# A change to a kernel

A Trainium2 kernel in raw Bass. Each change is traced through the code before it is run; then its result is given, and at the end why.

## The inputs

From the reference program:

~~~python
kernel_name = 'mk_flamingo_gated_d1_seqx_r4_68bb3c'
~~~

The reference program's inputs, by name, type and shape:

~~~text
x: float32 [16, 112, 512]
ctx_512: float32 [16, 375, 128]
g_xattn: float32 [1]
g_ffn: float32 [1]
L0_xattn_Wq: float32 [2048, 512]
L0_xattn_w_kc_q: float32 [16, 128, 384]
L0_xattn_w_kc_kv: float32 [16, 128, 128]
L0_xattn_W_qr: float32 [16, 384, 64]
L0_xattn_W_kr: float32 [16, 128, 64]
L0_xattn_Wo: float32 [512, 2048]
L0_ffn_gate_w: float32 [64, 512]
L0_ffn_gu_w: float32 [64, 256, 512]
L0_ffn_dp_w: float32 [64, 512, 128]
L0_ffn_sh_gate_w: float32 [128, 512]
L0_ffn_sh_up_w: float32 [128, 512]
L0_ffn_sh_down_w: float32 [512, 128]
L0_ffn_sh_gate1_w: float32 [1, 512]
~~~

## The kernel

This version passes the check below. Parts that the changes do not touch are left out, as marked.

~~~python
from contextlib import ExitStack
import numpy as np
import concourse.bass as bass
from concourse import mybir
F32 = mybir.dt.float32
F32R = mybir.dt.float32r
I32 = mybir.dt.int32
U32 = mybir.dt.uint32
ALU = mybir.AluOpType
ACT = mybir.ActivationFunctionType
AX_X = mybir.AxisListType.X
B, S, C = 16, 112, 512
L, D = 375, 128
H, K, Q, R = 16, 128, 384, 64
E, I, TOP = 64, 128, 8
EPS = 1e-5
P = 128
CJ = C // P
QC = 4
QW = Q // QC
LJ, LP = 3, L // 3
GB = 4
NG = B // GB
GT = GB * S
ROWS = H * S
RT = ROWS // P
TR = 96
MT = 3
CAP = TR * MT
STATIC = E * CAP
XW = C + 8
def rope_tables(length, dim):
    inv = (1.0 / np.float32(10000.0) ** (np.arange(0, dim, 2, dtype=np.float32) / np.float32(dim))).astype(np.float32)
    f = (np.arange(length, dtype=np.float32)[:, None] * inv[None, :]).astype(np.float32)
    sin = np.repeat(np.sin(f), 2, axis=-1).astype(np.float32)
    cos = np.repeat(np.cos(f), 2, axis=-1).astype(np.float32)
    return sin, cos
def shape_constants():
    sq, cq = rope_tables(S, Q)
    sk, ck = rope_tables(L, D)
    half = Q // 2
    sr = np.concatenate([-sq[:, :half], sq[:, half:]], axis=1)
    skn = np.concatenate([-sk[:, :D // 2], sk[:, D // 2:]], axis=1)
    qt = lambda a: np.ascontiguousarray(a.T.reshape(QC, QW, S).transpose(1, 0, 2))
    lt = lambda a: np.ascontiguousarray(a.reshape(LJ, LP, D).transpose(1, 0, 2))
    tri = np.triu(np.ones((S, S), np.float32), 1)
    return {
        "c_cos_q": qt(cq), "c_sin_q": qt(sr), "c_cos_k": lt(ck), "c_sin_k": lt(skn),
        "c_ident": np.eye(P, dtype=np.float32),
        "c_before": tri,
        "c_ones": np.ones((S, P), np.float32),
        "c_expert": np.tile(np.arange(E, dtype=np.float32), (S, 1)),
        "c_token": np.ascontiguousarray(np.arange(B * S, dtype=np.int32).reshape(B, S).T),
        "c_batch_token": np.arange(B * S, dtype=np.int32).reshape(B, S),
        "c_behind": np.ascontiguousarray((STATIC + np.arange(B * S * TOP, dtype=np.float32)).reshape(B, S, TOP)
                                         .transpose(1, 0, 2)),
        "c_minus_half": np.full((P, 1), -0.5, np.float32),
        "c_pad": np.concatenate([np.zeros((CAP, C), np.float32),
                                 (B * S + np.arange(CAP, dtype=np.int32)).view(np.float32)[:, None],
                                 np.zeros((CAP, XW - C - 1), np.float32)], axis=1),
        "c_pad_rows": np.zeros((CAP, C), np.float32),
    }
ORDER = (0, 2, 1, 3)
PLACE_OF = {c: i for i, c in enumerate(ORDER)}
NQ = NG * H
NBK = -(-RT // 4)
TB = 4
TURN_LAG, ATTEND_LAG = 4, 2
ALL_LAGS = TURN_LAG + ATTEND_LAG + 1
HALF = GB // 2 * RT + ALL_LAGS
PASSES = [tuple(range(g * GB, (g + 1) * GB)) for g in range(NG - 1)] + [(B - 4, B - 3), (B - 2, B - 1)]
STEPS = ("norm", "turn", "router", "choose", "place", "shared", "scatter low", "scatter high")
SLOTS = (1, 3, 5, 7, 7, 9, 9, 11)
NR = 32
R_LOGIT, R_VALUE, R_SHARED, R_MASK, R_SHIFT, R_RANKED, R_POS, R_BEHIND = 1, 2, 3, 7, 9, 15, 28, 29
NF, NO, NX, NW, NV, NP = 6, 2, 8, 2, 3, 4
NE, NXE = 3, 4
NY = 2 * MT
def between(g, slot):
    if g == 0:
        return []
    return [(step, (g - 1) * GB + i) for i in range(GB) for at, step in zip(SLOTS, STEPS) if 8 * i + at == slot]
def late_step(t):
    n = (t - HALF) // 2
    if t <= HALF or (t - HALF) % 2 == 0 or n >= 2 * len(STEPS):
        return None
    return STEPS[n % len(STEPS)], B - GB + n // len(STEPS)
LATE_LEFT = [(STEPS[n % len(STEPS)], B - GB + n // len(STEPS))
             for n in range((GB * RT + ALL_LAGS - HALF) // 2, 2 * len(STEPS))]
B1, B2 = B - 2, B - 1
END = ([(s, B1, 6) for s in STEPS[:3]] + [(s, B2, 5) for s in STEPS[:2]] + [(s, B1, 6) for s in STEPS[3:6]]
       + [("router in", B2, 5)] + [(s, B1, 6) for s in STEPS[6:]] + [("router out", B2, 5)]
       + [(s, B2, 5) for s in STEPS[3:]])
def scaled_by(n):
    if n % 2 == 0:
        return "act"
    g, t = n // (GB * RT), n % (GB * RT) + 2
    return "dve" if g == NG - 1 and HALF <= t else "pool"
SCALED = {}
for _n in range(B * RT):
    SCALED[_n] = scaled_by(_n), sum(scaled_by(m) == scaled_by(_n) for m in range(_n + 1))
def block_end(blk):
    return min(TB * blk + TB - 1, RT - 1)
def attend_at(t):
    i = t - TURN_LAG - ATTEND_LAG
    if not 0 <= i < GB * RT:
        return None
    b, tile = divmod(i, RT)
    return (b, tile // TB) if tile % TB == TB - 1 or tile == RT - 1 else None
def build(nc, a, out):
    with ExitStack() as ctx:
        def kept(name, shape, dt=F32):
            return ctx.enter_context(nc.sbuf_tensor(name, shape, dt))
        def sem(name):
            return ctx.enter_context(nc.semaphore(name))
        bank = [ctx.enter_context(nc.psum_tensor(f"bank{i}", [P, 512], F32)) for i in range(8)]
        m_dram = nc.dram_tensor("m_dram", [H, QW, QC * D], F32).ap()
        v_dram = nc.dram_tensor("v_dram", [H, D, C], F32).ap()
        xn2_dram = nc.dram_tensor("xn2_dram", [B * S, C], F32).ap()
        rows = nc.dram_tensor("rows", [STATIC + B * S * TOP, XW], F32).ap()
        behind_dram = nc.dram_tensor("behind_dram", [S, B, E], F32).ap()
        cos_q = kept("cos_q", [QW, QC, S])
        sin_q = kept("sin_q", [QW, QC, S])
        cos_k = kept("cos_k", [LP, LJ, D])
        sin_k = kept("sin_k", [LP, LJ, D])
        ident = kept("ident", [P, P])
        before = kept("before", [S, S])
        ones = kept("ones", [S, P])
        expert = kept("expert", [S, E])
        token = kept("token", [S, B], I32)
        slot_behind = kept("slot_behind", [S, B, TOP])
        minus_half = kept("minus_half", [P, 1])
        gates = kept("gates", [P, 2])
        tanh_g = kept("tanh_g", [P, 2])
        token_w = kept("token_w", [P, CJ, E + 1 + 2 * I])
        shared_out = kept("shared_out", [I, C])
        count = kept("count", [S, E])
        rounds = kept("rounds", [1, 1], I32)
        att_ctx = ExitStack()
        def sb(name, shape, dt=F32):
            return att_ctx.enter_context(nc.sbuf_tensor(name, shape, dt))
        wq = [sb(f"wq{i}", [P, CJ, K]) for i in range(NW)]
        wcq = [sb(f"wcq{i}", [K, Q]) for i in range(NW)]
        m_w = [sb(f"m_w{i}", [QW, QC, D]) for i in range(NW)]
        wq_s = [[sb(f"wq_s{i}{p}", [P, CJ, K], F32R) for p in "hl"] for i in range(2)]
        wcq_s = [[sb(f"wcq_s{i}{p}", [K, Q], F32R) for p in "hl"] for i in range(2)]
        v_raw = [sb(f"v_raw{i}", [D, C]) for i in range(NV)]
        v_w = [[sb(f"v_w{i}{p}", [D, C], F32R) for p in "hl"] for i in range(2)]
        xn_t = [sb(f"xn_t{p}", [P, CJ, GB, S], F32R) for p in "hl"]
        x_sb = [sb(f"x_sb{i}", [S, C]) for i in range(NX)]
        kv_raw = sb("kv_raw", [LP, LJ, D])
        kv_tmp = sb("kv_tmp", [LP, LJ, D])
        kv_full = sb("kv_full", [LP, LJ, D])
        kv_r = [[sb(f"kv_r{i}{p}", [LP, LJ, D], F32R) for p in "hl"] for i in range(2)]
        kv_t = [[sb(f"kv_t{i}{p}", [D, L + 1], F32R) for p in "hl"] for i in range(2)]
        row_max = sb("row_max", [P, NP])
        row_sum = sb("row_sum", [P, NP])
        row_inv = sb("row_inv", [P, NP])
        xn1 = sb("xn1", [S, C])
        xn2 = sb("xn2", [S, C])
        xn2_t = sb("xn2_t", [P, CJ, S])
        ln_stats = [sb(f"ln_stats{i}", [S, 16]) for i in range(GB + 1)]
        logit = sb("logit", [S, E + 1])
        left = sb("left", [S, E])
        mask = sb("mask", [S, E])
        rank_sb = sb("rank_sb", [S, E])
        soft = sb("soft", [S, E])
        weight = sb("weight", [S, E])
        behind = sb("behind", [S, E])
        scratch_e = sb("scratch_e", [S, TOP, E])
        top = sb("top", [S, TOP])
        top_i = sb("top_i", [S, TOP], U32)
        pair = sb("pair", [S, 3, TOP])
        pos_i = [sb(f"pos_i{i}", [S, TOP], I32) for i in range(2)]
        place8 = sb("place8", [S, 3, TOP])
        small = sb("small", [S, 8])
        sh_t = sb("sh_t", [S, I])
        sh_v = sb("sh_v", [S, I])
        sh_w = sb("sh_w", [S, I])
        sh_wt = sb("sh_wt", [I, S])
        with ExitStack() as turn_ctx:
            def turn_sb(name, shape, dt=F32):
                return turn_ctx.enter_context(nc.sbuf_tensor(name, shape, dt))
            q_hk = [[turn_sb(f"q_hk{i}{p}", [K, GT], F32R) for p in "hl"] for i in range(2)]
            q_rope = [turn_sb(f"q_rope{i}", [QW, QC, GT]) for i in range(2)]
            q_sin = turn_sb("q_sin", [QW, QC, GT])
        prob = [sb(f"prob{i}", [P, L]) for i in range(NP)]
        prob_t = [[sb(f"prob_t{i}{p}", [LP, LJ, TB * P], F32R) for p in "hl"] for i in range(2)]
        with ExitStack() as fold:
            def fsb(name, shape, dt=F32):
                return fold.enter_context(nc.sbuf_tensor(name, shape, dt))
            wqr = fsb("wqr", [R, H, Q])
            wkr = fsb("wkr", [R, H, D])
            wkv = fsb("wkv", [K, H, D])
            folded = [fsb(f"folded{i}", [P, C]) for i in range(NF)]
            wo = fsb("wo", [K, NO, C])
        x4 = sb("x4", [S, TOP // 2, XW])
        q_t = [sb(f"q_t{p}", [D, GB, H, S], F32R) for p in "hl"]
        def q_rows(part, b, at, width):
            return q_t[part][:, b % GB, :, :].rearrange("d h s -> d (h s)")[:, at:at + width]
        att_ctx.close()
        w_gu = [kept(f"w_gu{i}", [P, CJ, 2 * I]) for i in range(NE)]
        w_dp = [kept(f"w_dp{i}", [I, C]) for i in range(NE)]
        w_gu_s = [[kept(f"w_gu_s{i}{p}", [P, CJ, 2 * I], F32R) for p in "hl"] for i in range(2)]
        w_dp_s = [[kept(f"w_dp_s{i}{p}", [I, C], F32R) for p in "hl"] for i in range(3)]
        x_g = [kept(f"x_g{i}", [TR, MT, XW]) for i in range(NXE)]
        xg_t = [[kept(f"xg_t{i}{p}", [P, CJ, CAP], F32R) for p in "hl"] for i in range(2)]
        e_tanh = [kept(f"e_tanh{i}", [I, CAP]) for i in range(2)]
        e_half = [kept(f"e_half{i}", [I, CAP]) for i in range(2)]
        e_inner = [kept(f"e_inner{i}", [I, CAP]) for i in range(2)]
        e_inner_s = [[kept(f"e_inner_s{i}{p}", [I, CAP], F32R) for p in "hl"] for i in range(2)]
        y_sb = [kept(f"y_sb{i}", [TR, C]) for i in range(NY)]
        total = kept("total", [S, 4])
        l_x = kept("l_x", [S, C])
        l_y = kept("l_y", [S, C])
        l_weight = kept("l_weight", [S, 1])
        l_token = kept("l_token", [S, 1], I32)
        l_xt = kept("l_xt", [P, CJ, S])
        s_first, s_const, s_late, s_zero = sem("s_first"), sem("s_const"), sem("s_late"), sem("s_zero")
        s_tanh, s_pad, s_pad_rows = sem("s_tanh"), sem("s_pad"), sem("s_pad_rows")
        s_fold_qr, s_fold_kv, s_fold = sem("s_fold_qr"), sem("s_fold_kv"), sem("s_fold")
        s_fold_v, s_fold_a = sem("s_fold_v"), sem("s_fold_a")
        s_st = [sem(f"s_fold_st{i}") for i in range(NF)]
        s_wo = [sem(f"s_wo{i}") for i in range(NO)]
        s_x = [sem(f"s_x{i}") for i in range(NX)]
        s_wq_ld = [sem(f"s_wq_ld{i}") for i in range(NW)]
        s_wcq_ld = [sem(f"s_wcq_ld{i}") for i in range(NW)]
        s_mw_ld = [sem(f"s_mw_ld{i}") for i in range(NW)]
        s_vl = [sem(f"s_vl{i}") for i in range(NV)]
        s_kv = sem("s_kv")
        s_bn1, s_rs1, s_nm1 = sem("s_bn1"), sem("s_rs1"), sem("s_nm1")
        s_bn2, s_rs2, s_nm2 = sem("s_bn2"), sem("s_rs2"), sem("s_nm2")
        s_xt, s_xhi, s_xlow = sem("s_xt"), sem("s_xhi"), sem("s_xlow")
        s_wq_hi, s_wq_lo, s_wcq_hi, s_wcq_lo = sem("s_wq_hi"), sem("s_wq_lo"), sem("s_wcq_hi"), sem("s_wcq_lo")
        s_qp, s_hk_hi, s_hk_lo = sem("s_qp"), sem("s_hk_hi"), sem("s_hk_lo")
        s_ql, s_rope, s_radd = sem("s_ql"), sem("s_rope"), sem("s_radd")
        s_qd, s_qd_hi, s_qd_lo = sem("s_qd"), sem("s_qd_hi"), sem("s_qd_lo")
        s_krope, s_kt, s_kt_hi, s_kt_lo = sem("s_krope"), sem("s_kt"), sem("s_kt_hi"), sem("s_kt_lo")
        s_score, s_max, s_exp, s_inv = sem("s_score"), sem("s_max"), sem("s_exp"), sem("s_inv")
        s_scaled = {who: sem(f"s_scaled_{who}") for who in ("act", "pool", "dve")}
        s_pt, s_pt_hi, s_pt_lo = sem("s_pt"), sem("s_pt_hi"), sem("s_pt_lo")
        s_ctx, s_ctx_hi, s_ctx_lo = sem("s_ctx"), sem("s_ctx_hi"), sem("s_ctx_lo")
        s_v_hi, s_v_lo, s_o, s_x2 = sem("s_v_hi"), sem("s_v_lo"), sem("s_o"), sem("s_x2_made")
        s_x2tr, s_x2t, s_sh, s_sh_a, s_route = sem("s_x2tr"), sem("s_x2t"), sem("s_sh"), sem("s_sh_a"), sem("s_route")
        s_xn2_st, s_copies, s_behind_st = sem("s_xn2_st"), sem("s_copies"), sem("s_behind_st")
        s_base_st = [sem(f"s_base_st{i}") for i in range(NX)]
        s_tab, s_high = sem("s_tab"), sem("s_high")
        s_total, s_rounds = sem("s_total"), sem("s_rounds")
        s_ew = [sem(f"s_ew{i}") for i in range(NE)]
        s_ws_a, s_ws_v = sem("s_ws_a"), sem("s_ws_v")
        s_xg = [sem(f"s_xg{i}") for i in range(NXE)]
        s_et, s_et_a, s_et_v = sem("s_et"), sem("s_et_a"), sem("s_et_v")
        s_gu, s_tanh_e, s_inner, s_down = sem("s_gu"), sem("s_tanh_e"), sem("s_inner"), sem("s_down")
        s_y_a, s_y_v = sem("s_y_a"), sem("s_y_v")
        s_add = [sem(f"s_add{i}") for i in range(NY)]
        lp = {n: sem(f"s_loop_{n}") for n in ("load", "turn", "turned", "gu", "tanh", "half", "inner", "down",
                                              "y", "add", "stored")}
        def wait_attention_over(eng):
            eng.wait_ge(s_route, NR * B)
            eng.wait_ge(s_tab, 16 * TOP * B)
            eng.wait_ge(s_behind_st, 16 * B)
            eng.wait_ge(s_xn2_st, 16 * B)
            for i in range(NX):
                eng.wait_ge(s_base_st[i], 16 * (B // NX))
        def wait_adds_over(eng):
            eng.wait_ge(s_rounds, 3)
            for i in range(NY):
                eng.wait_ge(s_add[i], 16 * (E * MT // NY))
        def take(eng, name, value=1):
            eng.wait_ge(lp[name], value)
            eng.sem_clear(lp[name])
        def behind_loop(eng, body):
            n = eng.value_load(rounds[0:1, 0:1], min_val=0, max_val=B * S)
            with eng.If(n > 0):
                with eng.Fori(0, B) as b:
                    with eng.Fori(0, E) as x:
                        body(eng, b, x)
        def sync(sp):
            sp.dma_start(ident[:], a["c_ident"]).then_inc(s_first, 16)
            sp.dma_start(minus_half[:], a["c_minus_half"]).then_inc(s_first, 16)
            def load_x(b):
                if b >= NX:
                    sp.wait_ge(s_base_st[b % NX], 16 * (b // NX))
                sp.dma_start(x_sb[b % NX][:], a["x"][b * S:(b + 1) * S, :]).then_inc(s_x[b % NX], 16)
            def load_wq(n):
                if n < NQ:
                    if n >= NW:
                        sp.wait_ge(s_wq_lo, n - NW + 1)
                    sp.dma_start(wq[n % NW][:], a["w_q"][n % H]).then_inc(s_wq_ld[n % NW], 16)
            def load_wcq(n):
                if n < NQ:
                    if n >= NW:
                        sp.wait_ge(s_wcq_lo, n - NW + 1)
                    sp.dma_start(wcq[n % NW][:], a["w_cq"][n % H]).then_inc(s_wcq_ld[n % NW], 16)
            def load_mw(n):
                if n < NQ:
                    h = n % H
                    if n >= NW:
                        sp.wait_ge(s_qd, n - NW + 1)
                    sp.wait_ge(s_st[h % NF], 16 * (h // NF + 1))
                    sp.dma_start(m_w[n % NW][:], m_dram[h].rearrange("p (c d) -> p c d", d=D)).then_inc(s_mw_ld[n % NW], 16)
            def load_v(n):
                if n < len(PASSES) * H:
                    slot = H + n % H
                    if n >= NV:
                        sp.wait_ge(s_v_lo, n - NV + 1)
                    sp.wait_ge(s_st[slot % NF], 16 * (slot // NF + 1))
                    sp.dma_start(v_raw[n % NV][:], v_dram[n % H]).then_inc(s_vl[n % NV], 16)
            def load_wo(h):
                if h >= NO:
                    sp.wait_ge(s_fold, H + h - NO + 1)
                sp.dma_start(wo[:, h % NO, :], a["w_o"][h]).then_inc(s_wo[h % NO], 16)
            def load_context(b):
                if b:
                    sp.wait_ge(s_krope, 6 * (b - 1) + 3)
                sp.dma_start(kv_raw[:], a["ctx"][b].rearrange("(j p) d -> p j d", p=LP)).then_inc(s_kv, 16)
            def finish(step, b):
                if step == "norm":
                    sp.wait_ge(s_nm2, b + 1)
                    sp.dma_start(xn2_dram[b * S:(b + 1) * S, :], xn2[:]).then_inc(s_xn2_st, 16)
                if step in ("router", "router out"):
                    if b:
                        sp.wait_ge(s_tab, 16 * TOP * b)
                    sp.dma_start(x4[:, :, 0:C], xn2[:].unsqueeze(1).to_broadcast([S, TOP // 2, C])).then_inc(s_copies, 16)
                if step == "shared":
                    sp.wait_ge(s_route, NR * b + R_BEHIND)
                    sp.dma_start(behind_dram[:, b, :], behind[:]).then_inc(s_behind_st, 16)
                    sp.wait_ge(s_route, NR * (b + 1))
                    sp.dma_start(out[b * S:(b + 1) * S, :], x_sb[b % NX][:]).then_inc(s_base_st[b % NX], 16)
            for b in range(GB):
                load_x(b)
            for n in range(NW):
                load_wq(n)
            for n in range(NW):
                load_wcq(n)
            for dst, src in ((cos_q, "c_cos_q"), (sin_q, "c_sin_q"), (cos_k, "c_cos_k"), (sin_k, "c_sin_k")):
                sp.dma_start(dst[:], a[src]).then_inc(s_const, 16)
            for h in range(NO):
                load_wo(h)
            load_wq(NW)
            load_context(0)
            for h in range(H):
                if h % 2:
                    sp.wait_ge(s_fold_v, h // 2 + 1)
                else:
                    sp.wait_ge(s_fold_a, h // 2 + 1)
                sp.dma_start(m_dram[h], folded[h % NF][0:QW, :]).then_inc(s_st[h % NF], 16)
            for n in range(NW):
                load_mw(n)
            for h in range(NO, H):
                load_wo(h)
            for n in range(NV):
                load_v(n)
            sp.dma_start(gates[:, 0:1], a["g_xattn"].partition_broadcast(P)).then_inc(s_late, 16)
            sp.dma_start(gates[:, 1:2], a["g_ffn"].partition_broadcast(P)).then_inc(s_late, 16)
            for dst, src in ((before, "c_before"), (ones, "c_ones"), (expert, "c_expert"), (token, "c_token"),
                             (slot_behind, "c_behind"), (token_w, "token_w"), (shared_out, "shared_out")):
                sp.dma_start(dst[:], a[src]).then_inc(s_late, 16)
            sp.dma_start(out[B * S:, :], a["c_pad_rows"]).then_inc(s_zero, 16)
            def passes(p):
                for h in range(H):
                    load_v(p * H + h + NV)
            def pad_rows(x):
                sp.dma_start(rows[x * CAP:(x + 1) * CAP, :], a["c_pad"]).then_inc(s_pad_rows, 16)
            for g in range(NG):
                for h in range(H + 2):
                    if h < H:
                        if g * H + h + 1 < NQ:
                            load_wq(g * H + h + 1 + NW)
                        load_wcq(g * H + h + NW)
                        if g == 0:
                            pad_rows(2 * h)
                            pad_rows(2 * h + 1)
                    for step, b in between(g, 2 * h):
                        finish(step, b)
                    if h >= 2:
                        load_mw(g * H + h - 2 + NW)
                    for step, b in between(g, 2 * h + 1):
                        finish(step, b)
                for t in range(GB * RT + ALL_LAGS):
                    if g == NG - 1 and t == HALF:
                        passes(NG - 1)
                    if g == NG - 1 and late_step(t):
                        finish(*late_step(t))
                    if t < GB * RT:
                        b, i = g * GB + t // RT, t % RT
                        if i == 0 and b + GB < B:
                            load_x(b + GB)
                        if g == 0 and t < E - 2 * H:
                            pad_rows(2 * H + t)
                        if i == 7 and b + 1 < B:
                            load_context(b + 1)
                passes(g if g < NG - 1 else NG)
            def load_expert(x):
                if x >= NE:
                    sp.wait_ge(s_ws_v, 2 * (x - NE + 1))
                sp.dma_start(w_gu[x % NE][:], a["w_gu"][x]).then_inc(s_ew[x % NE], 16)
                sp.dma_start(w_dp[x % NE][:], a["w_dp"][x]).then_inc(s_ew[x % NE], 16)
            def load_rows(x):
                if x >= NXE:
                    for i in range(MT):
                        n = (x - NXE) * MT + i
                        sp.wait_ge(s_add[n % NY], 16 * (n // NY + 1))
                sp.dma_start(x_g[x % NXE][:], rows[x * CAP:(x + 1) * CAP, :].rearrange("(t p) w -> p t w", p=TR))\
                    .then_inc(s_xg[x % NXE], 16)
            sp.wait_ge(s_qp, NQ)
# ... lines 407 to 425 left out
            def body(eng, b, x):
                eng.dma_start(w_gu[0][:], a["w_gu"][bass.ds(x, 1)].rearrange("one p j i -> p (one j) i"))\
                   .then_inc(lp["load"], 16)
                eng.dma_start(w_dp[0][:], a["w_dp"][bass.ds(x, 1)].rearrange("one i c -> i (one c)"))\
                   .then_inc(lp["load"], 16)
                eng.dma_start(l_x[:], xn2_dram.rearrange("(b s) c -> b s c", s=S)[bass.ds(b, 1)]
                              .rearrange("one s c -> s (one c)")).then_inc(lp["load"], 16)
                eng.dma_start(l_weight[:], behind_dram[:, bass.ds(b, 1), bass.ds(x, 1)].rearrange("s one w -> s (one w)"),
                              allow_slow_non_contiguous=True)\
                   .then_inc(lp["load"], 16)
                eng.dma_start(l_token[:], a["c_batch_token"][bass.ds(b, 1)].rearrange("one s -> s one"))\
                   .then_inc(lp["load"], 16)
                take(eng, "stored")
            behind_loop(sp, body)
        def tensor(pe):
            def products(out_ap, weights, moving, first, last):
                (wh, wl), (mh, ml) = weights, moving
                pe.matmul(out_ap, wh, mh, start=first, stop=False)
                pe.matmul(out_ap, wh, ml, start=False, stop=False)
                return pe.matmul(out_ap, wl, mh, start=False, stop=last)
            def turn_x(b):
                pe.wait_ge(s_nm1, b + 1)
                if 0 < b < GB:
                    pe.wait_ge(s_xlow, b)
                if b >= GB:
                    pe.wait_ge(s_kt_lo, b - GB + 1)
                    if b % GB == 0 and b > GB:
                        pe.wait_ge(s_route, NR * (b - GB))
                for j in range(CJ):
                    m = pe.transpose(bank[7][:, j * S:(j + 1) * S], xn1[:, j * P:(j + 1) * P], ident[0:S, 0:S])
                m.then_inc(s_xt, 1)
# ... lines 457 to 487 left out
            def latent(g, h):
                n = g * H + h
                pe.wait_ge(s_wcq_lo, n + 1)
                pe.wait_ge(s_hk_lo, n + 1)
                if h == 0 and g:
                    pe.wait_ge(s_pt_lo, g * GB * RT)
                    pe.wait_ge(s_x2, g * GB)
                for i, c in enumerate(ORDER):
                    if h:
                        pe.wait_ge(s_rope, 8 * (n - 1) + 2 * (i + 1))
                    products(bank[1 + c][0:QW, 0:GT], [w[:, c * QW:(c + 1) * QW] for w in wcq_s[n % 2]],
                             [x[:] for x in q_hk[h % 2]], True, True).then_inc(s_ql, 1)
            def to_context(g, h):
                n = g * H + h
                pe.wait_ge(s_mw_ld[n % NW], 16 * (n // NW + 1))
                if h:
                    pe.wait_ge(s_qd_lo, n)
                for i, c in enumerate(ORDER):
                    pe.wait_ge(s_radd, QC * n + i + 1)
                    m = pe.matmul(bank[5][:, 0:GT], m_w[n % NW][:, c, :], q_rope[h % 2][:, c, :],
                                  start=(i == 0), stop=(i == QC - 1))
                m.then_inc(s_qd, 1)
            def score_tile(g, b, t):
                n = b * RT + t
                if t == 0:
                    pe.wait_ge(s_kt_lo, b + 1)
                    if b % GB == 0:
                        pe.wait_ge(s_qd_lo, (g + 1) * H)
                if n >= 3:
                    pe.wait_ge(s_exp, n - 2)
                products(bank[n % 3][:, 0:L + 1], [q_rows(p, b, t * P, P) for p in range(2)],
                         [k[:] for k in kv_t[b % 2]], True, True).then_inc(s_score, 1)
# ... lines 520 to 563 left out
            def router_in(b, bk):
                pe.wait_ge(s_x2t, b + 1)
                if b == B - GB:
                    pe.wait_ge(s_kt_lo, B)
                for j in range(CJ):
                    m = pe.matmul(bank[bk][0:S, 0:E + 1 + 2 * I], xn2_t[:, j, :], token_w[:, j, :],
                                  start=(j == 0), stop=(j == CJ - 1))
                m.then_inc(s_sh, 1)
# ... lines 572 to 666 left out
            def turn(x):
                pe.wait_ge(s_xg[x % NXE], 16 * (x // NXE + 1))
                for i in range(MT):
                    n = x * MT + i
                    if n >= 3:
                        pe.wait_ge(s_et_v, n - 2)
                    for j in range(CJ):
                        m = pe.transpose(bank[n % 3][:, j * TR:(j + 1) * TR], x_g[x % NXE][:, i, j * P:(j + 1) * P],
                                         ident[0:TR, 0:TR])
                    m.then_inc(s_et, 1)
            def inner(x):
                pe.wait_ge(s_ws_v, 2 * (x + 1))
                pe.wait_ge(s_et_v, MT * (x + 1))
                if x:
                    pe.wait_ge(s_inner, 4 * (x - 1) + 2)
                for bk, at in ((3, 0), (4, I)):
                    for j in range(CJ):
                        m = products(bank[bk][:, 0:CAP], [w[:, j, at:at + I] for w in w_gu_s[x % 2]],
                                     [t[:, j, :] for t in xg_t[x % 2]], j == 0, j == CJ - 1)
                m.then_inc(s_gu, 1)
            def down(x):
                pe.wait_ge(s_inner, 4 * (x + 1))
                for i in range(MT):
                    n = x * MT + i
                    if x and i % 2:
                        pe.wait_ge(s_y_v, x)
                    elif x:
                        pe.wait_ge(s_y_a, 2 * (x - 1) + i // 2 + 1)
                    products(bank[5 + i][0:TR, :], [w[:, i * TR:(i + 1) * TR] for w in e_inner_s[x % 2]],
                             [w[:] for w in w_dp_s[x % 3]], True, True).then_inc(s_down, 1)
            turn(0)
# ... lines 698 to 705 left out
            def body(eng, b, x):
                take(eng, "load", 80)
                for j in range(CJ):
                    m = eng.transpose(bank[0][:, j * S:(j + 1) * S], l_x[:, j * P:(j + 1) * P], ident[0:S, 0:S])
                m.then_inc(lp["turn"], 1)
                take(eng, "turned")
                for bk, at in ((2, 0), (3, I)):
                    for j in range(CJ):
                        m = eng.matmul(bank[bk][:, 0:S], w_gu[0][:, j, at:at + I], l_xt[:, j, :],
                                       start=(j == 0), stop=(j == CJ - 1))
                m.then_inc(lp["gu"], 1)
                take(eng, "inner")
                eng.matmul(bank[6][0:S, :], e_inner[0][:, 0:S], w_dp[0][:], start=True, stop=True).then_inc(lp["down"], 1)
            behind_loop(pe, body)
        def vector(dve):
            def stats_x(b):
                dve.wait_ge(s_x[b % NX], 16 * (b // NX + 1))
                if b > GB:
                    dve.wait_ge(s_nm1, b)
                st = ln_stats[min(b, GB)]
                dve.bn_stats(st[:, 0:6], x_sb[b % NX][:]).then_inc(s_bn1, 1)
                dve.wait_ge(s_bn1, 2 * b + 1)
                dve.bn_aggr(st[:, 6:8], st[:, 0:6]).then_inc(s_bn1, 1)
            def norm_x(b):
                st = ln_stats[min(b, GB)]
                if b:
                    dve.wait_ge(s_xt, b)
                dve.wait_ge(s_rs1, 2 * (b + 1))
                dve.tensor_scalar(xn1[:], x_sb[b % NX][:], st[:, 6:7], st[:, 0:1], ALU.subtract, ALU.mult)\
                   .then_inc(s_nm1, 1)
            def turn_x(b):
                dve.wait_ge(s_xhi, b + 1)
                dve.tensor_tensor(xn_t[1][:, :, b % GB, :], bank[7][:, 0:CJ * S].rearrange("p (j s) -> p j s", j=CJ),
                                  xn_t[0][:, :, b % GB, :], ALU.subtract).then_inc(s_xlow, 1)
            def rope_context(b):
# ... lines 741 to 750 left out
                dve.wait_ge(s_krope, 6 * b + 3)
                dve.tensor_tensor(kv_full[:], kv_full[:], kv_tmp[:], ALU.add).then_inc(s_krope, 1)
                dve.wait_ge(s_krope, 6 * b + 4)
                if b >= 2:
# ... lines 755 to 758 left out
            def turn_context(b):
                high, low = kv_t[b % 2]
                dve.wait_ge(s_kt_hi, b + 1)
                dve.tensor_tensor(low[:, 0:L], bank[7][:, 0:L], high[:, 0:L], ALU.subtract).then_inc(s_kt_lo, 1)
            def split_wcq(n):
                high, low = wcq_s[n % 2]
                dve.wait_ge(s_wcq_hi, n + 1)
                dve.tensor_tensor(low[:], wcq[n % NW][:], high[:], ALU.subtract).then_inc(s_wcq_lo, 1)
            def project(n):
                high, low = q_hk[n % 2]
                dve.wait_ge(s_hk_hi, n + 1)
                dve.tensor_tensor(low[:], bank[0][:, 0:GT], high[:], ALU.subtract).then_inc(s_hk_lo, 1)
# ... lines 771 to 783 left out
            def to_context(n):
                h = n % H
                dve.wait_ge(s_qd_hi, n + 1)
                dve.tensor_tensor(q_t[1][:, :, h, :], bank[5][:, 0:GT].rearrange("p (b s) -> p b s", b=GB),
                                  q_t[0][:, :, h, :], ALU.subtract).then_inc(s_qd_lo, 1)
            def score_tile(n):
                i = n % NP
                dve.wait_ge(s_score, n + 1)
                if n >= NP:
                    dve.wait_ge(s_exp, n - NP + 1)
                dve.tensor_reduce(row_max[:, i:i + 1], bank[n % 3][:, 0:L], AX_X, ALU.max, negate=True).then_inc(s_max, 1)
            def reciprocals(n):
                i = n % NP
                dve.wait_ge(s_exp, n + 1)
                if n >= NP:
                    who, value = SCALED[n - NP]
                    dve.wait_ge(s_scaled[who], value)
                dve.reciprocal(row_inv[:, i:i + 1], row_sum[:, i:i + 1]).then_inc(s_inv, 1)
            def normalise(n):
                i = n % NP
                if SCALED[n][0] == "dve":
                    dve.wait_ge(s_inv, n + 1)
                    dve.tensor_scalar(prob[i][:], prob[i][:], row_inv[:, i:i + 1], None, ALU.mult)\
                       .then_inc(s_scaled["dve"], 1)
            def split_low(b, t):
                n = b * RT + t
                high, low = (p[:, :, (t % TB) * P:(t % TB + 1) * P] for p in prob_t[(b * NBK + t // TB) % 2])
                dve.wait_ge(s_pt_hi, n + 1)
                dve.tensor_tensor(low, bank[3 + n % 2][0:LP, 0:LJ * P].rearrange("p (j r) -> p j r", j=LJ), high,
                                  ALU.subtract).then_inc(s_pt_lo, 1)
            def keep_context(b, blk):
                n, width = b * NBK + blk, min(TB, RT - TB * blk) * P
                dve.wait_ge(s_ctx_hi, n + 1)
                dve.tensor_tensor(q_rows(1, b, blk * TB * P, width), bank[5 + n % 2][:, 0:width],
                                  q_rows(0, b, blk * TB * P, width), ALU.subtract).then_inc(s_ctx_lo, 1)
            def project_out(p):
# ... lines 820 to 824 left out
                for b in PASSES[p]:
                    x, st = x_sb[b % NX], ln_stats[b % GB]
                    dve.wait_ge(s_o, (p + 1) * H)
                    if b == 0:
                        dve.wait_ge(s_tanh, 1)
                    dve.scalar_tensor_tensor(x[:], bank[4 + b % GB][0:S, :], tanh_g[0:S, 0:1], x[:], ALU.mult, ALU.add)\
                       .then_inc(s_x2, 1)
                    dve.wait_ge(s_x2, b + 1)
# ... lines 833 to 837 left out
            def router_out(b, bk):
                at = NR * b
                gate, up = (bank[bk][0:S, E + 1 + i * I:E + 1 + (i + 1) * I] for i in range(2))
                dve.wait_ge(s_sh_a, 5 * b + 2)
                if b:
                    dve.wait_ge(s_route, at)
                dve.tensor_copy(logit[:], bank[bk][0:S, 0:E + 1]).then_inc(s_route, 1)
                dve.scalar_tensor_tensor(sh_v[:], sh_t[:], 1.0, gate, ALU.add, ALU.mult).then_inc(s_route, 1)
                dve.wait_ge(s_route, at + R_VALUE)
                dve.scalar_tensor_tensor(sh_w[:], sh_v[:], 0.5, up, ALU.mult, ALU.mult).then_inc(s_route, 1)
# ... lines 848 to 871 left out
            def place(b):
                at = NR * b
                dve.wait_ge(s_sh, 4 * b + 2)
                dve.tensor_copy(rank_sb[:], bank[7][0:S, 0:E]).then_inc(s_route, 1)
                dve.tensor_tensor(count[:], count[:], mask[:], ALU.add).then_inc(s_route, 1)
                dve.wait_ge(s_route, at + R_RANKED)
                for k in range(TOP):
                    dve.scalar_tensor_tensor(scratch_e[:, k, :], expert[:], pair[:, 0, k:k + 1], rank_sb[:], ALU.is_equal,
                                             ALU.mult, accum_out=pair[:, 2, k:k + 1]).then_inc(s_route, 1)
                dve.wait_ge(s_route, at + 24)
                dve.scalar_tensor_tensor(place8[:, 0, :], pair[:, 0, :], float(CAP), pair[:, 2, :], ALU.mult, ALU.add)\
                   .then_inc(s_route, 1)
                dve.wait_ge(s_route, at + 25)
# ... lines 885 to 888 left out
                dve.wait_ge(s_route, at + 27)
                dve.tensor_tensor(pos_i[b % 2][:], place8[:, 0, :], place8[:, 2, :], ALU.add).then_inc(s_route, 1)
                if b:
                    dve.wait_ge(s_behind_st, 16 * b)
                dve.scalar_tensor_tensor(behind[:], rank_sb[:], float(CAP), weight[:], ALU.is_ge, ALU.mult)\
                   .then_inc(s_route, 1)
            def finish(step, b, bk):
# ... lines 896 to 915 left out
                if step == "shared":
                    dve.wait_ge(s_sh, 4 * (b + 1))
                    dve.tensor_scalar(small[:, 1:2], small[:, 0:1], 1.0, 0.5, ALU.add, ALU.mult).then_inc(s_route, 1)
                    dve.wait_ge(s_route, at + R_BEHIND + 1)
                    dve.tensor_tensor(small[:, 2:3], small[:, 1:2], tanh_g[0:S, 1:2], ALU.mult).then_inc(s_route, 1)
                    dve.wait_ge(s_route, at + R_BEHIND + 2)
                    dve.scalar_tensor_tensor(x_sb[b % NX][:], bank[bk][0:S, :], small[:, 2:3], x_sb[b % NX][:],
                                             ALU.mult, ALU.add).then_inc(s_route, 1)
            dve.wait_ge(s_first, 32)
            for part in (*kv_t[0], *kv_t[1]):
# ... lines 926 to 1002 left out
            dve.wait_ge(s_rounds, 1)
            dve.tensor_scalar(total[:, 1:2], total[:, 0:1], float(-CAP), 0.0, ALU.add, ALU.max).then_inc(s_rounds, 1)
            dve.wait_ge(s_rounds, 2)
            dve.tensor_copy(rounds[:], total[0:1, 1:2]).then_inc(s_rounds, 1)
            def turn(x):
                high, low = xg_t[x % 2]
                for i in range(MT):
                    n = x * MT + i
                    dve.wait_ge(s_et_a, n + 1)
                    dve.tensor_tensor(low[:, :, i * TR:(i + 1) * TR],
                                      bank[n % 3][:, 0:CJ * TR].rearrange("p (j t) -> p j t", j=CJ),
                                      high[:, :, i * TR:(i + 1) * TR], ALU.subtract).then_inc(s_et_v, 1)
            def split_expert(x):
                high, low = w_gu_s[x % 2]
                dve.wait_ge(s_ws_a, 2 * x + 1)
                dve.tensor_tensor(low[:], w_gu[x % NE][:], high[:], ALU.subtract).then_inc(s_ws_v, 1)
                high, low = w_dp_s[x % 3]
                dve.wait_ge(s_ws_a, 2 * x + 2)
                dve.tensor_tensor(low[:], w_dp[x % NE][:], high[:], ALU.subtract).then_inc(s_ws_v, 1)
            def inner(x):
                i = x % 2
                high, low = e_inner_s[i]
                dve.wait_ge(s_tanh_e, x + 1)
                dve.scalar_tensor_tensor(e_half[i][:], e_tanh[i][:], 1.0, bank[3][:, 0:CAP], ALU.add, ALU.mult)\
                   .then_inc(s_inner, 1)
                dve.wait_ge(s_inner, 4 * x + 1)
# ... lines 1029 to 1036 left out
            def down(x):
                n = x * MT + 1
                dve.wait_ge(s_down, n + 1)
                if n >= NY:
                    dve.wait_ge(s_add[n % NY], 16 * (n // NY))
                dve.tensor_scalar(y_sb[n % NY][:], bank[6][0:TR, :], x_g[x % NXE][:, 1, C + 1:C + 2], None, ALU.mult)\
                   .then_inc(s_y_v, 1)
            turn(0)
# ... lines 1045 to 1054 left out
            def body(eng, b, x):
                take(eng, "tanh")
                eng.scalar_tensor_tensor(e_half[0][:, 0:S], e_tanh[0][:, 0:S], 1.0, bank[2][:, 0:S], ALU.add, ALU.mult)\
                   .then_inc(lp["half"], 1)
                take(eng, "half")
                eng.scalar_tensor_tensor(e_inner[0][:, 0:S], e_half[0][:, 0:S], 0.5, bank[3][:, 0:S], ALU.mult, ALU.mult)\
                   .then_inc(lp["inner"], 1)
            behind_loop(dve, body)
        def scalar(act):
            def turn_x(b):
                act.wait_ge(s_xt, b + 1)
                if b >= GB:
                    act.wait_ge(s_qp, b // GB * H)
                act.activation(xn_t[0][:, :, b % GB, :], bank[7][:, 0:CJ * S].rearrange("p (j s) -> p j s", j=CJ),
                               ACT.Copy).then_inc(s_xhi, 1)
            def turn_context(b):
                act.wait_ge(s_kt, b + 1)
                if b >= 2:
                    act.wait_ge(s_score, RT * (b - 1))
                act.activation(kv_t[b % 2][0][:, 0:L], bank[7][:, 0:L], ACT.Copy).then_inc(s_kt_hi, 1)
            def split_wq(n):
                if n < NQ:
                    act.wait_ge(s_wq_ld[n % NW], 16 * (n // NW + 1))
                    if n >= 2:
                        act.wait_ge(s_qp, n - 1)
                    act.activation(wq_s[n % 2][0][:], wq[n % NW][:], ACT.Copy).then_inc(s_wq_hi, 1)
            def split_wcq(n):
                act.wait_ge(s_wcq_ld[n % NW], 16 * (n // NW + 1))
                if n >= 2:
                    act.wait_ge(s_ql, QC * (n - 1))
                act.activation(wcq_s[n % 2][0][:], wcq[n % NW][:], ACT.Copy).then_inc(s_wcq_hi, 1)
            def project(n):
                act.wait_ge(s_qp, n + 1)
                if n >= 2:
                    act.wait_ge(s_ql, QC * (n - 1))
                act.activation(q_hk[n % 2][0][:], bank[0][:, 0:GT], ACT.Copy).then_inc(s_hk_hi, 1)
            def to_context(n):
                g, h = divmod(n, H)
                act.wait_ge(s_qd, n + 1)
                if h == 0 and g:
                    act.wait_ge(s_o, g * H)
                if n == 0:
                    for i in range(NF):
                        act.wait_ge(s_st[i], 16 * len(range(i, 2 * H, NF)))
                act.activation(q_t[0][:, :, h, :], bank[5][:, 0:GT].rearrange("p (b s) -> p b s", b=GB), ACT.Copy)\
                   .then_inc(s_qd_hi, 1)
            def exponentials(n):
                i = n % NP
                act.wait_ge(s_max, n + 1)
                if n >= NP:
                    act.wait_ge(s_pt, n - NP + 1)
                    act.wait_ge(s_inv, n - NP + 1)
                act.activation(prob[i][:], bank[n % 3][:, 0:L], ACT.Exp, bias=row_max[:, i:i + 1],
                               accum_out=row_sum[:, i:i + 1]).then_inc(s_exp, 1)
            def normalise(n):
                i = n % NP
                if SCALED[n][0] == "act":
                    act.wait_ge(s_inv, n + 1)
                    act.activation(prob[i][:], prob[i][:], ACT.Copy, scale=row_inv[:, i:i + 1])\
                       .then_inc(s_scaled["act"], 1)
            def split_high(b, t):
                n, blk = b * RT + t, b * NBK + t // TB
                act.wait_ge(s_pt, n + 1)
                if blk >= 2:
                    act.wait_ge(s_ctx, blk - 1)
                act.activation(prob_t[blk % 2][0][:, :, (t % TB) * P:(t % TB + 1) * P],
                               bank[3 + n % 2][0:LP, 0:LJ * P].rearrange("p (j r) -> p j r", j=LJ), ACT.Copy)\
                   .then_inc(s_pt_hi, 1)
            def keep_context(b, blk):
                n, width = b * NBK + blk, min(TB, RT - TB * blk) * P
                act.wait_ge(s_ctx, n + 1)
                act.activation(q_rows(0, b, blk * TB * P, width), bank[5 + n % 2][:, 0:width], ACT.Copy)\
                   .then_inc(s_ctx_hi, 1)
            def project_out(p):
                for h in range(H):
                    n = p * H + h
                    act.wait_ge(s_vl[n % NV], 16 * (n // NV + 1))
                    if n >= 2:
                        act.wait_ge(s_o, n - 1)
                    act.activation(v_w[n % 2][0][:], v_raw[n % NV][:], ACT.Copy).then_inc(s_v_hi, 1)
            def router_out(b, bk):
                act.wait_ge(s_sh, 4 * b + 1)
                if b:
                    act.wait_ge(s_route, NR * b)
                act.activation(sh_t[:], bank[bk][0:S, E + 1:E + 1 + I], ACT.Tanh, scale=0.5).then_inc(s_sh_a, 1)
                act.activation(small[:, 0:1], bank[bk][0:S, E:E + 1], ACT.Tanh, scale=0.5).then_inc(s_sh_a, 1)
# ... lines 1141 to 1219 left out
                finish(step, b, bk)
            wait_attention_over(act)
            def turn(x):
                for i in range(MT):
                    n = x * MT + i
                    act.wait_ge(s_et, n + 1)
                    if x >= 2:
                        act.wait_ge(s_gu, x - 1)
                    act.activation(xg_t[x % 2][0][:, :, i * TR:(i + 1) * TR],
                                   bank[n % 3][:, 0:CJ * TR].rearrange("p (j t) -> p j t", j=CJ), ACT.Copy)\
                       .then_inc(s_et_a, 1)
            def split_expert(x):
                act.wait_ge(s_ew[x % NE], 32 * (x // NE + 1))
                if x >= 2:
                    act.wait_ge(s_gu, x - 1)
                act.activation(w_gu_s[x % 2][0][:], w_gu[x % NE][:], ACT.Copy).then_inc(s_ws_a, 1)
                if x >= 3:
                    act.wait_ge(s_down, MT * (x - 2))
                act.activation(w_dp_s[x % 3][0][:], w_dp[x % NE][:], ACT.Copy).then_inc(s_ws_a, 1)
            def inner(x):
                act.wait_ge(s_gu, x + 1)
                if x >= 2:
                    act.wait_ge(s_inner, 4 * (x - 1))
                act.activation(e_tanh[x % 2][:], bank[3][:, 0:CAP], ACT.Tanh, scale=0.5).then_inc(s_tanh_e, 1)
            def down(x):
                for i in (0, 2):
                    n = x * MT + i
                    act.wait_ge(s_down, n + 1)
                    if n >= NY:
                        act.wait_ge(s_add[n % NY], 16 * (n // NY))
                    act.activation(y_sb[n % NY][:], bank[5 + i][0:TR, :], ACT.Copy,
                                   scale=x_g[x % NXE][:, i, C + 1:C + 2]).then_inc(s_y_a, 1)
            turn(0)
            split_expert(0)
            for x in range(E + 1):
                if x + 1 < E:
                    turn(x + 1)
                    split_expert(x + 1)
                if x < E:
                    inner(x)
                if x >= 1:
                    down(x - 1)
            wait_adds_over(act)
            def body(eng, b, x):
                take(eng, "turn")
                eng.activation(l_xt[:], bank[0][:, 0:CJ * S].rearrange("p (j t) -> p j t", j=CJ), ACT.Copy)\
                   .then_inc(lp["turned"], 1)
                take(eng, "gu")
                eng.activation(e_tanh[0][:, 0:S], bank[2][:, 0:S], ACT.Tanh, scale=0.5).then_inc(lp["tanh"], 1)
                take(eng, "down")
                eng.activation(l_y[:], bank[6][0:S, :], ACT.Copy, scale=l_weight[:]).then_inc(lp["y"], 1)
            behind_loop(act, body)
        def gpsimd(pool):
            def spread(st, s_bn, s_rs, b):
                pool.wait_ge(s_bn, 2 * (b + 1))
                pool.tensor_scalar(st[:, 0:1], st[:, 7:8], EPS, None, ALU.add).then_inc(s_rs, 1)
                pool.wait_ge(s_rs, 2 * b + 1)
                pool.tensor_tensor(st[:, 0:1], st[:, 0:1], minus_half[0:S, :], ALU.pow).then_inc(s_rs, 1)
            def split_wq(n):
                if n < NQ:
                    high, low = wq_s[n % 2]
                    pool.wait_ge(s_wq_hi, n + 1)
                    pool.tensor_tensor(low[:], wq[n % NW][:], high[:], ALU.subtract).then_inc(s_wq_lo, 1)
            def latent(n):
                o = q_rope[n % 2]
                for i, c in enumerate(ORDER):
                    pool.wait_ge(s_rope, 8 * n + (4 if i < 2 else 8))
                    pool.tensor_tensor(o[:, c, :], o[:, c, :], q_sin[:, c, :], ALU.add).then_inc(s_radd, 1)
            def normalise(n):
                i = n % NP
                if SCALED[n][0] == "pool":
                    pool.wait_ge(s_inv, n + 1)
                    pool.tensor_scalar(prob[i][:], prob[i][:], row_inv[:, i:i + 1], None, ALU.mult)\
                        .then_inc(s_scaled["pool"], 1)
            def project_out(p):
                for b in PASSES[p]:
                    spread(ln_stats[b % GB], s_bn2, s_rs2, b)
            def finish(step, b):
                half = {"scatter low": range(TOP // 2), "scatter high": range(TOP // 2, TOP)}.get(step, ())
                for k in half:
                    if k == 0:
                        pool.wait_ge(s_route, NR * b + R_POS)
                        pool.wait_ge(s_copies, 16 * (b + 1))
                        pool.wait_ge(s_pad_rows, 16 * E)
                        pool.wait_ge(s_pad, 6)
                    if k == TOP // 2:
                        pool.wait_ge(s_high, b + 1)
                    pool.indirect_dma_start(rows, bass.IndirectOffsetOnAxis(ap=pos_i[b % 2][:, k:k + 1], axis=0),
                                            x4[:, k % (TOP // 2), :], None).then_inc(s_tab, 16)
            pool.wait_ge(s_first, 32)
            for b in range(GB):
                spread(ln_stats[b], s_bn1, s_rs1, b)
            split_wq(0)
            for g in range(NG):
                for h in range(H + 2):
                    if h < H:
                        split_wq(g * H + h + 1)
                    if 1 <= h <= H:
                        latent(g * H + h - 1)
                    for step, b in between(g, 2 * h):
                        finish(step, b)
                    for step, b in between(g, 2 * h + 1):
                        finish(step, b)
                for t in range(GB * RT + ALL_LAGS):
                    if g == NG - 1 and t == HALF:
                        project_out(NG - 1)
                    if g == NG - 1 and late_step(t):
                        finish(*late_step(t))
                    if 0 <= t - 2 < GB * RT:
                        normalise(g * GB * RT + t - 2)
                    if t < GB * RT:
                        b, i = g * GB + t // RT, t % RT
                        if i == 2 and b + GB < B:
                            spread(ln_stats[GB], s_bn1, s_rs1, b + GB)
                project_out(g if g < NG - 1 else NG)
            for step, b in LATE_LEFT:
                finish(step, b)
            for step, b, _ in END:
                finish(step, b)
            wait_attention_over(pool)
            def add(x):
                if x:
                    for n in range((x - 1) * MT, x * MT):
                        pool.wait_ge(s_add[n % NY], 16 * (n // NY + 1))
                else:
                    pool.wait_ge(s_zero, 16)
                for i in range(MT):
                    n = x * MT + i
                    if i % 2:
                        pool.wait_ge(s_y_v, x + 1)
                    else:
                        pool.wait_ge(s_y_a, 2 * x + i // 2 + 1)
                    pool.indirect_dma_start(out, bass.IndirectOffsetOnAxis(
                        ap=x_g[x % NXE][:, i, C:C + 1].bitcast(I32), axis=0), y_sb[n % NY][:], None, compute_op=ALU.add).then_inc(s_add[n % NY], 16)
            for x in range(E):
                add(x)
            wait_adds_over(pool)
            def body(eng, b, x):
                take(eng, "y")
                eng.indirect_dma_start(out, bass.IndirectOffsetOnAxis(ap=l_token[:], axis=0), l_y[:], None,
                                       compute_op=ALU.add).then_inc(lp["add"], 16)
                take(eng, "add", 16)
                eng.nop().then_inc(lp["stored"], 1)
            behind_loop(pool, body)
        block = ctx.enter_context(nc.Block())
        block.sync(sync)
        block.tensor(tensor)
        block.vector(vector)
        block.scalar(scalar)
        block.gpsimd(gpsimd)
def lay_out(x, ctx_512, g_xattn, g_ffn, L0_xattn_Wq, L0_xattn_w_kc_q, L0_xattn_w_kc_kv, L0_xattn_W_qr, L0_xattn_W_kr,
            L0_xattn_Wo, L0_ffn_gate_w, L0_ffn_gu_w, L0_ffn_dp_w, L0_ffn_sh_gate_w, L0_ffn_sh_up_w, L0_ffn_sh_down_w,
            L0_ffn_sh_gate1_w):
    cut = lambda w: np.asarray(w).T.reshape(CJ, P, -1).transpose(1, 0, 2)
    arrays = {
        "x": np.asarray(x).reshape(B * S, C),
        "ctx": np.asarray(ctx_512),
        "g_xattn": np.asarray(g_xattn), "g_ffn": np.asarray(g_ffn),
        "w_q": np.asarray(L0_xattn_Wq).reshape(H, K, CJ, P).transpose(0, 3, 2, 1),
        "w_cq": np.asarray(L0_xattn_w_kc_q),
        "w_qr": np.asarray(L0_xattn_W_qr).transpose(2, 0, 1),
        "w_kr": np.asarray(L0_xattn_W_kr).transpose(2, 0, 1),
        "w_kv": np.asarray(L0_xattn_w_kc_kv).transpose(1, 0, 2),
        "w_o": np.asarray(L0_xattn_Wo).reshape(C, H, K).transpose(1, 2, 0),
        "token_w": cut(np.concatenate([np.asarray(w) for w in (L0_ffn_gate_w, L0_ffn_sh_gate1_w, L0_ffn_sh_gate_w,
                                                               L0_ffn_sh_up_w)])),
        "shared_out": np.asarray(L0_ffn_sh_down_w).T,
        "w_gu": np.asarray(L0_ffn_gu_w).reshape(E, 2 * I, CJ, P).transpose(0, 3, 2, 1),
        "w_dp": np.asarray(L0_ffn_dp_w).transpose(0, 2, 1),
    }
    arrays.update(shape_constants())
    return {k: np.ascontiguousarray(v) for k, v in arrays.items()}
def kernel(**inputs):
    import concourse.bacc as _bacc
    from concourse.bass_utils import run_bass_kernel_spmd as _run
    nc = _bacc.Bacc("TRN2", target_bir_lowering=False, num_devices=1)
    arrays = lay_out(**inputs)
    aps = {n: nc.dram_tensor(f"in_{n}", v.shape, mybir.dt.from_np(v.dtype), kind="ExternalInput").ap()
           for n, v in arrays.items()}
    out = nc.dram_tensor("out", [B * S + CAP, C], F32, kind="ExternalOutput").ap()
    build(nc, aps, out)
    r = _run(nc, [{f"in_{n}": v for n, v in arrays.items()}], core_ids=[0])
    return np.asarray(r.results[0]["out"])[:B * S].reshape(B, S, C)
~~~

## The check

Each version is built for the chip and then run in the instruction-level simulator with its race detector on. The run must end, and the outputs must be finite and agree with the reference within bounds. A version can fail by a data race, a semaphore race, a deadlock, NaN or inf, wrong values, a read of memory that it has not written, or a refusal by the build. The simulator fills memory that was never written with NaN and refuses most reads of bytes that still belong to an earlier tile. The race detector takes semaphore waits and drains, with what follows from them, as order. Queue order serves between TensorE's matmuls and transposes, except in the row-tile case below; on another engine it does not order a compute instruction's write after an earlier compute instruction's read, whatever the distance. It also counts as data races, when nothing orders them, two engines on one PSUM bank and 32-partition quadrant, reads included; two matmuls from different row tiles of one tiling mode into one bank and quadrant; and two Pool instructions in which different Q7 cores both read or both write the same 16 partitions, the cores being counted from each operand's start partition. A wait on an engine's compute instruction covers its earlier compute instructions. Most reads of SBUF or PSUM bytes last written under another tensor's name are refused, padding included.

## Change 1, to the kernel above

~~~diff
--- before.py
+++ after.py
@@ -24,7 +24,7 @@
 GT = GB * S
 ROWS = H * S
 RT = ROWS // P
-TR = 96
+TR = 64
 MT = 3
 CAP = TR * MT
 STATIC = E * CAP
~~~

### Trace

1. The diff has one hunk: `TR` goes from 96 to 64.
   - `CAP = TR * MT` goes from 288 to 192, and `STATIC = E * CAP` from 18432 to 12288.
   - It resizes `c_pad`, `c_pad_rows`, `c_behind`, `rows`, `out`, `x_g`, `xg_t`, `e_tanh`, `e_half`, `e_inner`, `e_inner_s` and `y_sb`. Banks 0-7 are used at new widths. No semaphore count contains `TR` or `CAP`.

2. Shapes. `load_rows` takes 192 rows with `"(t p) w -> p t w", p=TR`, so t = 3 = `MT`. For x = 0 the rows are 0:192, for x = 31 they are 5952:6144, and for x = 63 they are 12096:12288, which ends at `STATIC`. `c_pad` is [192, 520] and matches each `pad_rows` destination. Its indices are 1792 to 1983, and `out` has 1984 rows. All of these stay in bounds.

3. Does TensorE accept the new sizes? `turn` transposes [64,128] with `ident[0:64, 0:64]` into columns j*64, so the last chunk is 192:256 of a 512-column bank. `inner` writes 192 columns into banks 3 and 4. `down` takes stationary slices 0:64, 64:128 and 128:192 and writes `bank[5 + i][0:64, :]`. All outputs start at partition 0. The transposes contract over 64 rows and always start at partition 0, so no second row tile enters their banks. Bank reuse is held by `pe.wait_ge(s_et_v, n - 2)`: n = 3 waits for 1, n = 100 for 98, n = 191 for 189.

4. Space: every resized SBUF buffer shrinks or keeps its per-partition bytes, and no buffer grows. The loop body slices `e_tanh[0][:, 0:S]` at 112, inside 192.

5. Does every token still find a row? There are 1792*8 = 14336 choices over 64 experts, a mean of 224, above 192. Some expert must overflow, so `total - CAP` is positive and `behind_loop` runs its 16*64 = 1024 trips. At 288 that path may never have run. The printed part of `place` gives `expert*CAP + rank`; the redirection of ranks at or above `CAP` is in left-out lines. The largest possible row is 12288 + 14335 = 26623, exact in fp32 and inside `rows`.

6. Are overflow choices computed exactly once? The static experts read only rows below 12288. `behind` is `(rank_sb >= CAP) * weight`, saved in `behind_dram` for all b. In the loop `l_y` is bank 6 times `l_weight`, which is zero for choices kept statically. `(tanh+1)*gate`, then `*0.5*up`, is the gated product again. Each scatter uses 112 different tokens, so no index repeats within one DMA.

7. Is the loop ordered? First trip: SP's five loads bring `load` to 80; PE takes it, transposes and raises `turn`. ACT raises `turned`, PE raises `gu`, ACT raises `tanh`. DVE raises and takes `half`, then raises `inner`. PE raises `down`, ACT raises `y`, Pool scatters, takes `add` at 16 and raises `stored`. SP takes that before the next loads. Trip 500 and trip 1023 repeat the chain, and one trip is in flight at a time.

8. Clears: could the next `load` increments meet PE's old clear? PE clears before the transpose whose `turn` leads to `stored`, and SP loads only after `stored`. The clears of `turn`, `gu` and `down` precede ACT increments, that of `inner` a PE increment, and that of `y` Pool's `stored`. The clear of `add` precedes the `nop`. The `nop` raises `stored` after a wait on the DMA's full 16, so it is not standing in for DMA completion. The Trainium skill on DMA says accumulates on the same bytes need the earlier semaphore; `take(eng, "add", 16)` supplies that.

9. Entry to the loop: `wait_adds_over` covers all 192 scatters, `s_add` reaching 16*32 on each of six semaphores, and `rounds`. Scatters depend on `y_sb`, `down`, `inner` and the transposed rows, so the banks and `e_*` buffers are free. It is printed for ACT and Pool; SP's counterpart is in left-out lines. The loaded `n` is at most 1792 - 192 = 1600, under `max_val=B * S`.

10. Weighing: static sizes close. The riskiest new access is the overflow loop's repeated accumulate into `out`, closed by `take(eng, "add", 16)` and then `take(eng, "stored")`. Residual risk lies in left-out placement lines and in the length of 1024 serial trips. The forecast is a pass.

Verdict before the run: it passes the check (chance of passing: 80 in 100).

### Result

The version deadlocked.

~~~text
DeadlockException: Deadlock detected!
simulate(): machine quiescent with 5 timeline(s) still parked — deadlock:
  The program has branches, so an instruction said to be still to come may never run.
  Core 0: PL is stuck at I-25947 (DMACopy, kernel.py:1359): it waits for descriptor-ring space: Sem234 is 0 and must be >= 1088.
  Core 0: ACT is stuck at I-23497 (ISA, kernel.py:271): s_loop_turn (Sem226) is 0 and must be >= 1. PE I-12065 (Matmult, kernel.py:709) adds 1 on each pass of its loop, and PE is stuck in that loop at I-12061.
  Core 0: DVE is stuck at I-18778 (ISA, kernel.py:271): s_loop_tanh (Sem229) is 0 and must be >= 1. ACT I-23501 (Activation, kernel.py:1268) adds 1 on each pass of its loop, and ACT is stuck in that loop at I-23497.
  Core 0: PE is stuck at I-12061 (ISA, kernel.py:271): s_loop_load (Sem225) is 0 and must be >= 80. SP I-1537 (DMACopy, kernel.py:427) adds 16 on each pass of its loop, and SP is stuck in that loop at I-1561; 4 more instructions would add to it.
  Core 0: SP is stuck at I-1561 (ISA, kernel.py:271): s_loop_stored (Sem235) is 0 and must be >= 1. PL I-25949 (ISA, kernel.py:271) adds 1 on each pass of its loop, and PL is stuck in that loop at I-25947.
~~~

## Trying a fix

The wait that stops Pool is for descriptor-ring space: Sem234 is 0 and must be >= 1088. In the order of `lp`, with `load` at Sem225, Sem234 is `s_loop_add`. The value is 16*68, the total after 68 scatters, but `take(eng, "add", 16)` clears it on every trip, so it never passes 16. Once a scatter needs that space, Pool parks; SP lacks `stored`, and PE, ACT and DVE wait along the chain. With `CAP` at 192, overflow is certain and opens the long loop, so step 7's repetition to trip 1023 fails. A repair must keep cleared completions off Pool's ring. Batch b's tokens are consecutive rows, so SP can load those rows, Pool add `l_y`, and SP store them. No other printed Pool DMA semaphore is cleared.

~~~diff
--- before.py
+++ after.py
@@ -52,5 +52,4 @@
         "c_expert": np.tile(np.arange(E, dtype=np.float32), (S, 1)),
         "c_token": np.ascontiguousarray(np.arange(B * S, dtype=np.int32).reshape(B, S).T),
-        "c_batch_token": np.arange(B * S, dtype=np.int32).reshape(B, S),
         "c_behind": np.ascontiguousarray((STATIC + np.arange(B * S * TOP, dtype=np.float32)).reshape(B, S, TOP)
                                          .transpose(1, 0, 2)),
@@ -215,5 +214,5 @@
         l_y = kept("l_y", [S, C])
         l_weight = kept("l_weight", [S, 1])
-        l_token = kept("l_token", [S, 1], I32)
+        l_out = kept("l_out", [S, C])
         l_xt = kept("l_xt", [P, CJ, S])
         s_first, s_const, s_late, s_zero = sem("s_first"), sem("s_const"), sem("s_late"), sem("s_zero")
@@ -434,7 +433,11 @@
                               allow_slow_non_contiguous=True)\
                    .then_inc(lp["load"], 16)
-                eng.dma_start(l_token[:], a["c_batch_token"][bass.ds(b, 1)].rearrange("one s -> s one"))\
-                   .then_inc(lp["load"], 16)
-                take(eng, "stored")
+                out_rows = out[0:B * S, :].rearrange("(b s) c -> b s c", s=S)[bass.ds(b, 1)]\
+                    .rearrange("one s c -> s (one c)")
+                eng.dma_start(l_out[:], out_rows).then_inc(lp["load"], 16)
+                take(eng, "add")
+                eng.dma_start(out_rows, l_y[:]).then_inc(lp["stored"], 16)
+                take(eng, "stored", 16)
+            wait_adds_over(sp)
             behind_loop(sp, body)
         def tensor(pe):
@@ -1357,8 +1360,5 @@
             def body(eng, b, x):
                 take(eng, "y")
-                eng.indirect_dma_start(out, bass.IndirectOffsetOnAxis(ap=l_token[:], axis=0), l_y[:], None,
-                                       compute_op=ALU.add).then_inc(lp["add"], 16)
-                take(eng, "add", 16)
-                eng.nop().then_inc(lp["stored"], 1)
+                eng.tensor_tensor(l_y[:], l_y[:], l_out[:], ALU.add).then_inc(lp["add"], 1)
             behind_loop(pool, body)
         block = ctx.enter_context(nc.Block())
~~~

Pool issues no DMA in the loop, so no ring space hangs on a cleared count. `load` still reaches 80; SP takes Pool's `add`, stores, and takes `stored` at 16 before it reads `out` again. `wait_adds_over(sp)` puts the first read after the static scatters. `l_out` needs 2048 bytes per partition, less than the 6144 by which `xg_t` shrank. The risks are the store to a register-held row offset and the left-out placement code. A pass is likely. Chance of passing: 80 in 100.

The patched version passed the check.

The pass confirms that the loop ends and the outputs agree once Pool issues no DMA there; the patched version was not run on a chip. It cures the fault and keeps `TR` at 64. It gives up the accumulating scatter for a load, an add and a store, which is safe because one trip is in flight at a time. `wait_adds_over(sp)` was not tested alone and may repeat a left-out wait. The patch takes the scatter and its cleared count away together. Here the part that the clear plays rests on the message and the printed `take`.

## Why change 1 failed

The rule comes from the message, since the printed kernel writes no such wait: the ring accounting expects a running total of completed scatters, so a Pool DMA's semaphore must not be cleared by `sem_clear` alone while later Pool DMAs still need the space. Before the change, likely only a false `n > 0` protected these lines.

For a chip this is unclear. Every earlier scatter had completed, so ring space was probably free. If the ring wait is an instruction in the program, a chip would hang too.

The trace in hindsight. Step 7 went wrong: "Trip 500 and trip 1023 repeat the chain". It followed only the written waits and assumed that a Pool DMA inside a loop needs nothing else. Step 8 then treated the clear of `add` as a question of order alone ("The clear of `add` precedes the `nop`") and never asked who else counts on that semaphore.

The code shows the difference: `eng.sem_clear(lp[name])` runs on every trip, while the other printed Pool scatters (`s_tab`, `s_add`) count up without a clear. The Trainium skill's DMA page says that SWDGE descriptors occupy rings in SBUF, which made ring reuse a place to test.

Step 5 had the right lead: overflow is certain, and at 288 the path may never have run. Its counts, and those of steps 2 and 9, hold. Step 1 has a slip that did not matter: `c_behind` keeps its shape, [112, 16, 8], and only its values move with `STATIC`. Banks 5 to 7 likewise keep their 512 columns in `down`; only their rows fall from 96 to 64. Step 10 named as the closing line the very `take` that breaks the count.

To carry over. When a runtime loop issues enough Pool DMAs to need ring space that earlier ones used, check that their completion semaphore keeps a running total over the trips, also where a size change is the first thing to send execution into the loop, because the descriptor-ring wait seen here counts on it and a `sem_clear` alone in each trip defeats it.
